# Double-buffered Q/K parts, a new instruction order for the attention batches on TensorE, ScalarE and VectorE, and a new spread of the scatter steps over the expert units

A Trainium2 kernel in raw Bass, reviewed for correctness before it was run.

## The reference

~~~python
import numpy as np
import jax
import jax.numpy as jnp
def _softmax(x, axis=-1):
    return jax.nn.softmax(x, axis=axis)
def _gelu(x):
    return jax.nn.gelu(x, approximate=True)
def _silu(x):
    return jax.nn.silu(x)
def _sigmoid(x):
    return jax.nn.sigmoid(x)
def _layernorm(x, axis=-1, eps=1e-05):
    m = jnp.mean(x, axis=axis, keepdims=True)
    v = jnp.var(x, axis=axis, keepdims=True)
    return (x - m) / jnp.sqrt(v + eps)
def _scatter_add(tgt, idx, src, axis=0):
    return tgt.at[idx].add(src)
def _segment_sum(src, seg, n):
    return jax.ops.segment_sum(src, seg, n)
kernel_name = 'mk_adj_ffn_d1_adj_r2_1f863c'
def setup_inputs(seed: int=0):
    np.random.seed(seed)
    _w = jnp.asarray
    def _rec_inputs():
        import jax
        import jax.numpy as jnp
        _gk = jax.random.key(seed)
        x = -0.0002928 + 1 * jax.random.normal(jax.random.fold_in(_gk, 1), (32, 256, 256), jnp.float32)
        _a = jax.random.bernoulli(jax.random.fold_in(_gk, 2), 0.0625, (256, 256))
        adj = _a.astype(jnp.int32)
        return (x, adj)
    x, adj = _rec_inputs()
    def _L0_gnn_setup():
        import jax, jax.numpy as jnp
        import numpy as np
        D_MODEL = 256
        NUM_HEADS = 8
        D_HEAD = D_MODEL // NUM_HEADS
        B, N = (4, 1024)
        key = jax.random.key(seed)
        ks = jax.random.split(key, 10)
        s = 1.0 / np.sqrt(D_MODEL)
        inp = {'h': jax.random.normal(ks[0], (B, N, D_MODEL), dtype=jnp.float32), 'adj': jax.random.randint(ks[1], (N, N), 0, 2, dtype=jnp.int32), 'Wq': jax.random.uniform(ks[2], (D_MODEL, D_MODEL), jnp.float32, -s, s), 'bq': jax.random.uniform(ks[3], (D_MODEL,), jnp.float32, -s, s), 'Wk': jax.random.uniform(ks[4], (D_MODEL, D_MODEL), jnp.float32, -s, s), 'bk': jax.random.uniform(ks[5], (D_MODEL,), jnp.float32, -s, s), 'Wv': jax.random.uniform(ks[6], (D_MODEL, D_MODEL), jnp.float32, -s, s), 'bv': jax.random.uniform(ks[7], (D_MODEL,), jnp.float32, -s, s), 'Wo': jax.random.uniform(ks[8], (D_MODEL, D_MODEL), jnp.float32, -s, s), 'bo': jax.random.uniform(ks[9], (D_MODEL,), jnp.float32, -s, s)}
        return inp
    _L0_gnn_all = _L0_gnn_setup()
    _L0_gnn_in = {k: v for k, v in _L0_gnn_all.items() if k in ('Wq', 'bq', 'Wk', 'bk', 'Wv', 'bv', 'Wo', 'bo')}
    del _L0_gnn_all
    def _L0_ffn_setup():
        import jax, jax.numpy as jnp
        import numpy as np
        NEXPERTS = 16
        key = jax.random.key(seed)
        k1, k2, k3, k4 = jax.random.split(key, 4)
        B, S, D = (4, 1024, 256)
        E, Sets, F = (16, 4, 32)
        scale = 0.02
        return {'x': jax.random.normal(k1, (B, S, D), dtype=jnp.float32), 'controller': jax.random.normal(k2, (D, E, Sets), dtype=jnp.float32) * scale, 'f1': jax.random.normal(k3, (D, E, Sets, F), dtype=jnp.float32) * scale, 'f2': jax.random.normal(k4, (E, Sets, F, D), dtype=jnp.float32) * scale}
    _L0_ffn_all = _L0_ffn_setup()
    _L0_ffn_in = {k: v for k, v in _L0_ffn_all.items() if k in ('controller', 'f1', 'f2')}
    del _L0_ffn_all
    return {'x': x, 'adj': adj, 'L0_gnn_Wq': _L0_gnn_in['Wq'], 'L0_gnn_bq': _L0_gnn_in['bq'], 'L0_gnn_Wk': _L0_gnn_in['Wk'], 'L0_gnn_bk': _L0_gnn_in['bk'], 'L0_gnn_Wv': _L0_gnn_in['Wv'], 'L0_gnn_bv': _L0_gnn_in['bv'], 'L0_gnn_Wo': _L0_gnn_in['Wo'], 'L0_gnn_bo': _L0_gnn_in['bo'], 'L0_ffn_controller': _L0_ffn_in['controller'], 'L0_ffn_f1': _L0_ffn_in['f1'], 'L0_ffn_f2': _L0_ffn_in['f2']}
def reference(x, adj, L0_gnn_Wq, L0_gnn_bq, L0_gnn_Wk, L0_gnn_bk, L0_gnn_Wv, L0_gnn_bv, L0_gnn_Wo, L0_gnn_bo, L0_ffn_controller, L0_ffn_f1, L0_ffn_f2):
    import jax
    import jax.numpy as jnp
    def _L0_gnn_ref(h, adj, Wq, bq, Wk, bk, Wv, bv, Wo, bo):
        import jax, jax.numpy as jnp
        import numpy as np
        D_MODEL = 256
        NUM_HEADS = 8
        D_HEAD = D_MODEL // NUM_HEADS
        B, N = (4, 1024)
        b, n, _ = h.shape
        def split_heads(x):
            return x.reshape(b, n, NUM_HEADS, D_HEAD).transpose(0, 2, 1, 3)
        q = split_heads(h @ Wq.T + bq)
        k = split_heads(h @ Wk.T + bk)
        v = split_heads(h @ Wv.T + bv)
        scale = 1.0 / np.sqrt(D_HEAD)
        scores = jnp.einsum('bhqd,bhkd->bhqk', q, k) * scale
        mask = (adj == 0)[None, None, :, :]
        scores = jnp.where(mask, -jnp.inf, scores)
        attn = jax.nn.softmax(scores, axis=-1)
        out = jnp.einsum('bhqk,bhkd->bhqd', attn, v)
        out = out.transpose(0, 2, 1, 3).reshape(b, n, D_MODEL)
        return out @ Wo.T + bo
    def _L0_ffn_ref(x, controller, f1, f2):
        import jax, jax.numpy as jnp
        import numpy as np
        NEXPERTS = 16
        B, S, D = x.shape
        t = NEXPERTS
        grouped = x.reshape(B, S // t, t, D)
        cont_logits = jnp.einsum('bgtd,des->bgtes', grouped, controller)
        tie = jnp.linspace(0.0, 1e-06, t, dtype=x.dtype).reshape(t, 1, 1)
        cont_logits = cont_logits + tie
        cont_perm = (cont_logits == jnp.max(cont_logits, axis=-3, keepdims=True)).astype(x.dtype)
        intermediate = jnp.einsum('bgtd,desf->bgtesf', grouped, f1)
        inner = jnp.einsum('bgtesf,bgtes->bgesf', intermediate, cont_perm)
        inner = jax.nn.relu(inner)
        inter2 = jnp.einsum('bgesf,esfd->bgesd', inner, f2)
        result = jnp.einsum('bgesd,bgtes->bgtd', inter2, cont_perm)
        return result.reshape(B, S, D)
    x = x + _L0_gnn_ref(_layernorm(x, axis=-1), adj, L0_gnn_Wq, L0_gnn_bq, L0_gnn_Wk, L0_gnn_bk, L0_gnn_Wv, L0_gnn_bv, L0_gnn_Wo, L0_gnn_bo)
    x = x + _L0_ffn_ref(_layernorm(x, axis=-1), L0_ffn_controller, L0_ffn_f1, L0_ffn_f2)
    return x
_drawn_inputs = setup_inputs
def setup_inputs(seed=0):
    import zlib
    import numpy as np
    out = dict(_drawn_inputs(seed))
    spreads = {}
    factors = {'L0_gnn_bq': 28.886, 'L0_gnn_bk': 64.0, 'L0_gnn_bv': 2.804}
    for name, (base, spread) in spreads.items():
        noise = np.random.default_rng([zlib.crc32(name.encode()), seed]).standard_normal(out[name].shape)
        drawn = base * np.exp(spread * noise) if base else spread * noise
        out[name] = jnp.asarray(drawn.astype(out[name].dtype))
    for name, factor in factors.items():
        out[name] = (out[name] * factor).astype(out[name].dtype)
    return out
~~~

## The kernel before

This version passed the check below.

Parts that the change does not touch are left out, as marked.

~~~python
from contextlib import ExitStack
import numpy as np
import concourse.bass as bass
from concourse import mybir
F32 = mybir.dt.float32
F32R = mybir.dt.float32r
BF16 = mybir.dt.bfloat16
I32 = mybir.dt.int32
ALU = mybir.AluOpType
ACT = mybir.ActivationFunctionType
AX = mybir.AxisListType
P = 128
HEADS = 8
EPS = 1e-5
MASKED = 3.0e38
HIGHEST = 3.4e38
T = 16
def gnn_moe_kernel(nc, x, adj, Wq, bq, Wk, bk, Wv, bv, Wo, bo, controller, f1, f2, out):
    B, N, D = x.shape
    DH = D // HEADS
    KT = D // P
    QT = N // P
    G = HEADS * DH // P
    HPG = P // DH
    PAIRS = HEADS // 2
    SCALE = float(1.0 / np.sqrt(DH))
    TILES = B * N // P
    ES = controller.shape[1] * controller.shape[2]
    F = f1.shape[3]
    CT = 16
    CHUNKS = TILES // CT
    UT = 4
    UNITS = CT // UT
    GPT = P // T
    CG = CT * GPT
    CP = CG // 2
    QUADS = ES // 4
    SLOTS = 4
    INNERS = 8
    PAIRS_OF_BANKS = 3
    assert D == 2 * P and N == 2 * P and DH == 32 and ES == 64 and F == 32 and CG == P and B % 4 == 0
    scratch = nc.dram_tensor("scratch", (CHUNKS * CG, ES * D), F32, kind="Internal").ap()
# ... lines 43 to 51 left out
    with ExitStack() as ctx:
        def sb(name, shape, dt=F32):
            return ctx.enter_context(nc.sbuf_tensor(name, shape, dt))
        def sem(name):
            return ctx.enter_context(nc.semaphore(name))
# ... lines 57 to 74 left out
        sums = sb("sums", [P, HEADS, QT])
        rsum = sb("rsum", [P, HEADS, QT])
        nanv = sb("nanv", [P, 2, QT])
        floor = (nc.sbuf_base + 31) // 32 * 32
        at = [floor]
        def place(name, shape, dt=F32):
            v = nc.alloc_sbuf_tensor_at(name, shape, dt, offset=at[0])
            at[0] += int(np.prod(shape[1:])) * (2 if dt == BF16 else 4)
            return v
        parts = place("parts", [P, 4, G, N], F32R)
        stack = place("stack", [P, 2, HPG, 2, G * N], F32R)
        PTs = place("PTs", [P, HEADS, QT * N])
        Ps = place("Ps", [P, 2, QT, 2, N])
        WT = place("WT", [P, 4, KT, D])
        Vs = place("Vs", [P, 2, QT, D])
        hT = place("hT", [P, KT, N])
        rexp = place("rexp", [P, QT, D])
        rbc = place("rbc", [P, G, N])
        hn = place("hn", [P, QT, D])
        OT = place("OT", [P, G, N])
        bob = place("bob", [P, 2, D])
        masks = place("masks", [P, QT, N])
        attention_end = at[0]
        bvx = Ps[:, 0, 0, :, 0:P]
# ... lines 99 to 102 left out
        XS = place("XS", [P, KT, ES, CG])
        h2 = place("h2", [P, 2, UT, D])
        h2T = place("h2T", [P, KT, UT * P])
        LT = h2T[:, 0, :]
        permT = place("permT", [P, CT * P])
        inner = h2T[:, :, :].rearrange("p k (b g) -> p (k b) g", g=CG)
        stage = place("stage", [P, SLOTS, 4, D])
        XRlast = nc.alloc_sbuf_tensor_at("XRlast", [P, CT, 4, D], F32, offset=floor)
        XR = stage
# ... lines 112 to 115 left out
        banks = ctx.enter_context(nc.psum_tensor("bank", [P, 8, 512], F32))
        bank = [banks[:, i, :] for i in range(8)]
        S = bank[0:3]
        PTb = bank[4:6]
        Ob = bank[6]
        M = (bank[7], bank[3])
# ... lines 122 to 171 left out
        block = ctx.enter_context(nc.Block())
        def in_loop(n):
            return not isinstance(n, int)
        def batches(eng, body):
            body(0, 0, False)
            body(1, 1, False)
            with eng.Fori(1, B // 2 - 2) as i:
                for par in range(2):
                    body(i * 2 + par, par, False)
            for b in range(B - 4, B):
                body(b, b % 2, b == B - 1)
        def xbatch(v, b):
            return v[:, b * QT:b * QT + QT, :] if isinstance(b, int) else v[:, bass.ds(b * QT, QT), :]
        def xtile(i):
            return X1[:, i, :] if isinstance(i, int) else X1[:, bass.ds(i, 1), :].rearrange("p o d -> p (o d)")
        def prev(b):
            return b - 1
        def s_bank(n):
            return S[n % 3]
        def copy_selected(copy, tile, hf):
            first = GPT * tile + 4 * hf
            return copy(XS[:, :, :, first:first + 4].rearrange("p k e (j two) -> p k e j two", two=2),
                        banks[:, 4 + 2 * hf:6 + 2 * hf, 0:2 * P].rearrange("p j (k two e) -> p k e j two", k=KT, two=2))
        def out_bank(s):
            return bank[(7, 0, 1, 2)[s % 4]]
        def first_bank(q, hf):
            return 4 + 2 * ((2 * q + hf) % PAIRS_OF_BANKS) if (2 * q + hf) % PAIRS_OF_BANKS < 2 else 2
        def products(q, hf):
            b = first_bank(q, hf)
            return stage[:, q % SLOTS, 2 * hf:2 * hf + 2, :], banks[:, b:b + 2, 0:D]
        def uses_of_slot(s):
            return (QUADS - s + SLOTS - 1) // SLOTS
        def relu_half(q):
            return QUADS // 2, q // 2
        @block.sync
        def _(sp):
            for k, W in enumerate((Wq, Wk, Wv, Wo)):
                sp.dma_start(wtmp[:, 2 * k:2 * k + 2, :], W.rearrange("(t p) i -> p t i", p=P)).then_inc(w_in, 16)
            sp.dma_start(adjs, adj.rearrange("(t p) k -> p t k", p=P)).then_inc(w_in, 16)
            def load_x(b, par):
                if in_loop(b) or (b - par) * 8 > 0:
                    sp.wait_ge(x_in[par], (b - par) * 8)
                sp.dma_start(xbatch(X1, b), xbatch(xt, b)).then_inc(x_in[par], 16)
            def stack_parts(b, par):
                sp.wait_ge(q_saved, b + 1)
                sp.wait_ge(k_saved, b + 1)
                for j in range(HPG):
                    src = parts[32 * j:32 * j + 32, :, :, :].rearrange("p s g n -> p s (g n)")
                    for r, chosen in enumerate((slice(0, 3, 2), slice(0, 4, 3), slice(1, 3, 1), slice(1, 4, 2))):
                        sp.dma_start(stack[32 * r:32 * r + 32, par, j, :, :].bitcast(F32), src[:, chosen, :].bitcast(F32))\
                            .then_inc(stacked[par][j // 2], 16)
            for b in range(4):
                load_x(b, b % 2)
            stack_parts(0, 0)
            stack_parts(1, 1)
            with sp.Fori(1, B // 2 - 1) as i:
                for par in range(2):
                    load_x(i * 2 + (2 + par), par)
                for par in range(2):
                    stack_parts(i * 2 + par, par)
            stack_parts(B - 2, 0)
            stack_parts(B - 1, 1)
            sp.dma_start(f1s[:, :, :, :], f1.rearrange("(t p) e s f -> p t (e s) f", p=P)).then_inc(ffn_in, 16)
            for half in range(2):
                sp.dma_start(ctl[:, :, half, :], controller.rearrange("(t p) e s -> p t (e s)", p=P)).then_inc(ffn_in, 16)
            sp.dma_start(f2s[:, :, :], f2.rearrange("e s f d -> (e s f) d").rearrange("(q p) d -> p q d", p=P))\
              .then_inc(ffn_in, 16)
            def move(c, q):
                n = c * QUADS + q
                sp.wait_ge(st_dve, n + 1)
                sp.wait_ge(st_act, n + 1)
                sp.dma_start(by_group(c, q), stage[:, q % SLOTS, :, :].rearrange("p j d -> p (j d)"))\
                    .then_inc(moved[q % SLOTS], 16)
            def gather(c, tile):
                if tile == 0:
                    for i, m in enumerate(moved):
                        sp.wait_ge(m, (c + 1) * uses_of_slot(i) * 16)
                elif tile >= SLOTS:
                    sp.wait_ge(sc_ready, c * (CT // 2) + tile // 2 - 1)
                sp.dma_start(XR[:, tile % SLOTS, :, :], by_expert(c, tile)).then_inc(gathered[tile % SLOTS], 16)
            def store(c, s):
                n = c * (CT // 2) + s
                sp.wait_ge(fin_done, n + 1)
                tiles = slice(2 * n, 2 * n + 2) if isinstance(n, int) else bass.ds(n * 2, 2)
                sp.dma_start(ot[:, tiles, :], X1[:, tiles, :]).then_inc(out_done, 16)
            with sp.Fori(0, CHUNKS - 1) as c:
                for q in range(QUADS):
# ... lines 259 to 268 left out
            for i, m in enumerate(moved):
                sp.wait_ge(m, CHUNKS * uses_of_slot(i) * 16)
            for i in range(4):
                rows = slice((CHUNKS - 1) * CG + 4 * GPT * i, (CHUNKS - 1) * CG + 4 * GPT * (i + 1))
# ... lines 273 to 275 left out
            for s in range(CT // 2):
                store(CHUNKS - 1, s)
            sp.wait_ge(out_done, CHUNKS * (CT // 2) * 16)
        @block.gpsimd
        def _(pool):
# ... lines 281 to 289 left out
            def add_bo(b, par, last):
                pool.wait_ge(ln_done, b + 1)
                xb = xbatch(X1, b)
                nc.gpsimd.tensor_tensor(xb, xb, bob[:, :, :], ALU.add).then_inc(bo_added, 1)
            batches(pool, add_bo)
            def keep(c, u):
# ... lines 296 to 307 left out
        def _(pe):
# ... lines 309 to 337 left out
            def q_project(b):
# ... lines 339 to 345 left out
                project(0, M[1], q_ready)
            def k_project(b):
                pe.wait_ge(hT_saved, b + 1)
                project(1, M[0], k_ready)
            def v_project(b):
                pe.wait_ge(k_saved, b + 1)
                for t in range(QT):
# ... lines 353 to 355 left out
                last.then_inc(v_ready, 1)
            def scores(b, par, n):
                pr, t = divmod(n, 2)
                if pr < 2 and t == 0:
                    pe.wait_ge(stacked[par][pr], 128 * (b // 2 + 1) if isinstance(b, int) else (b - par) * 64 + 128)
                before = n - 3 if n > 2 else (-2, -1, -3)[n]
                if in_loop(b) or b * 8 + before + 1 > 0:
                    pe.wait_ge(max_done, b * 8 + before + 1)
                for h in range(2):
                    g, j = divmod(2 * pr + h, HPG)
# ... lines 366 to 368 left out
                last.then_inc(s_ready, 1)
            def p_transpose(b, h):
                pr = h // 2
                if h % 2 == 0:
# ... lines 373 to 379 left out
                last.then_inc(pt_ready, 1)
            def pv(b, par, g):
                pe.wait_ge(pt_dve, b * 4 + 2 * g + 2)
                pe.wait_ge(pt_act, b * 4 + 2 * g + 2)
# ... lines 384 to 393 left out
                last.then_inc(pv_ready, 1)
            def r_transpose(b, last):
                pe.wait_ge(rexp_done, b + 1)
                if not last:
# ... lines 398 to 405 left out
                last.then_inc(rbc_ready, 1)
            def o_project(b):
                pe.wait_ge(onorm_done, b + 1)
                pe.wait_ge(rbc_saved, b + 1)
# ... lines 410 to 414 left out
            h_transpose(0)
            q_project(0)
            k_project(0)
            v_project(0)
            h_transpose(1)
            def batch(b, par, last):
                first = isinstance(b, int) and b == 0
                late = isinstance(b, int) and b >= B - 2
                scores(b, par, 0)
                if not last:
                    k_project(b + 1)
                if not first:
                    p_transpose(prev(b), 6)
                    p_transpose(prev(b), 7)
                scores(b, par, 1)
                if not last:
                    q_project(b + 1)
                scores(b, par, 2)
                if not first:
                    pv(prev(b), 1 - par, 1)
                p_transpose(b, 0)
                scores(b, par, 3)
                p_transpose(b, 1)
                scores(b, par, 4)
                scores(b, par, 5)
                if not last:
                    v_project(b + 1)
                if not first:
                    r_transpose(prev(b), last)
                p_transpose(b, 2)
                scores(b, par, 6)
                p_transpose(b, 3)
                scores(b, par, 7)
                if not late:
                    h_transpose(b + 2)
                if not first:
                    o_project(prev(b))
                pv(b, par, 0)
                p_transpose(b, 4)
                p_transpose(b, 5)
            batches(pe, batch)
            p_transpose(B - 1, 6)
            p_transpose(B - 1, 7)
            pv(B - 1, 1, 1)
            r_transpose(B - 1, True)
            o_project(B - 1)
            pe.wait_ge(ffn_in, 16 * 4)
            pe.wait_ge(zeroed, 1 + T)
            pe.wait_ge(res_done, B)
# ... lines 464 to 470 left out
            def logits(n):
                pe.wait_ge(h2T_saved, n + 1)
                if in_loop(n) or n > 0:
                    pe.wait_ge(perm_saved, n)
                for k in range(KT):
# ... lines 476 to 500 left out
            def expand(c, q):
                if q > 1:
                    per, before = relu_half(q - 2)
                    pe.wait_ge((in_act, in_dve)[q % 2], c * per + before + 1)
                for k in range(KT):
                    for j in range(4):
# ... lines 507 to 510 left out
            def contract(c, q):
                n = c * QUADS + q
                per, before = relu_half(q)
                pe.wait_ge((in_act, in_dve)[q % 2], c * per + before + 1)
                if q == 1:
                    if in_loop(c) or c > 0:
# ... lines 517 to 527 left out
            def scatter_last(s):
# ... lines 529 to 540 left out
                last.then_inc(sc_ready, 1)
            def scatter(c, s):
                n = c * (CT // 2) + s
                if s == 0:
# ... lines 545 to 549 left out
                    pe.wait_ge(gathered[tile % SLOTS], (c * (CT // SLOTS) + tile // SLOTS + 1) * 16)
                    for j in range(4):
                        pr = (2 * s + tt) * 4 + j
                        last = nc.tensor.matmul(bank[3][32 * j:32 * j + 32, tt * D:tt * D + D],
                                                permT[:, pr * 32:pr * 32 + 32], XR[:, tile % SLOTS, j, :],
                                                start=True, stop=True)
                last.then_inc(sc_ready, 1)
            def unit(c, u, front, back):
                n = c * UNITS + u + 1
                if back and u > 0:
                    scatter(c - 1, 2 * u)
                select(c, u, 0)
                if front:
                    unit_transpose(n, (u + 1) % 2)
                select(c, u, 1)
                if front:
                    logits(n)
                if back and u == 0:
                    scatter(c - 1, 0)
                select(c, u, 2)
                if back:
                    scatter(c - 1, 2 * u + 1)
                select(c, u, 3)
                if front:
                    one_hot_transpose(n, (u + 1) % 2)
            def experts(c):
                pe.wait_ge(sel_dve, (c + 1) * CT)
                pe.wait_ge(sel_act, (c + 1) * CT)
                expand(c, 0)
                for q in range(QUADS):
                    if q + 1 < QUADS:
                        expand(c, q + 1)
                    contract(c, q)
            unit_transpose(0, 0)
            logits(0)
# ... lines 585 to 587 left out
            experts(0)
            with pe.Fori(1, CHUNKS - 1) as c:
                for u in range(UNITS):
                    unit(c, u, True, True)
# ... lines 592 to 598 left out
        def _(act):
            for t, b in ((bqs, bq), (bks, bk), (bvs, bv)):
                act.dma_start(t[:, :], b.rearrange("(g p) -> p g", p=P), allow_slow_non_contiguous=True).then_inc(w_in, 16)
            act.dma_start(bob[:, :, :], bo.partition_broadcast(P).unsqueeze(1).broadcast_to([P, 2, D])).then_inc(w_in, 16)
            act.wait_ge(w_in, 16 * 9)
            nc.scalar.mul(bqs[:, :], bqs[:, :], -SCALE).then_inc(act_chain, 1)
            for k in range(4):
                act.wait_ge(wt_ready, k + 1)
                nc.scalar.mul(WT[:, k, :, :], bank[k][:, :], -SCALE if k == 0 else 1.0).then_inc(wt_saved, 1)
            act.wait_ge(act_chain, 1)
            def save_hT(b):
                act.wait_ge(hT_ready, b + 1)
                nc.scalar.copy(hT[:, :, :], M[0][:, :]).then_inc(hT_saved, 1)
            def apply_norm(b, par):
                c = QT * par
                act.wait_ge(root_done, b + 1)
                if in_loop(b) or b > 0:
                    act.wait_ge(hT_ready, b)
                for t in range(QT):
                    last = nc.scalar.activation(hn[:, t, :], xtile(b * QT + t), ACT.Identity,
                                                bias=shift[:, c + t:c + t + 1], scale=root[:, 1, c + t:c + t + 1])
                last.then_inc(ln_done, 1)
            def save_v(b, par):
                act.wait_ge(v_ready, b + 1)
                nc.scalar.copy(Vs[:, par, :, :], M[0][:, :].rearrange("p (t d) -> p t d", t=QT)).then_inc(v_saved, 1)
            def save_high(b, par, which, ready, bias, done):
                act.wait_ge(ready, b + 1)
                if which == 1 or isinstance(b, int) and b == 0:
                    for h in range(2):
                        if in_loop(b) or stacked_before(b, par) > 0:
                            act.wait_ge(stacked[1 - par][h], stacked_before(b, par))
                for g in range(G):
                    last = nc.scalar.activation(parts[:, 2 * which, g, :], M[1 - which][:, g * N:g * N + N], ACT.Identity,
                                                bias=bias[:, g:g + 1])
                last.then_inc(done, 1)
            def stacked_before(b, par):
                return 128 * ((b + 1) // 2) if isinstance(b, int) else (b + par) * 64
            def save_q(b, par):
                save_high(b, par, 0, q_ready, bqs, q_high)
            def save_k(b, par):
                save_high(b, par, 1, k_ready, bks, k_high)
            def exps(b, n):
                pr, t = divmod(n, 2)
                if n == 0:
                    if in_loop(b) or b > 0:
                        act.wait_ge(rexp_done, b)
                act.wait_ge(max_done, b * 8 + n + 1)
                for h in range(2):
                    last = nc.scalar.activation(Ps[:, pr % 2, t, h, :], Ps[:, pr % 2, t, h, :],
                                                ACT.Exp, bias=nmax[:, pr % 2, t, h:h + 1], scale=-1.0,
                                                accum_out=sums[:, 2 * pr + h, t:t + 1])
                last.then_inc(exp_done, 1)
            def save_pt(b, h):
                act.wait_ge(pt_ready, b * 8 + h + 1)
                if in_loop(b) or 2 * b + h // 4 - 1 > 0:
                    act.wait_ge(pv_ready, 2 * b + h // 4 - 1)
                nc.scalar.copy(PTs[:, h, :], PTb[h % 2][:, :]).then_inc(pt_act, 1)
            def save_rbc(b):
                act.wait_ge(rbc_ready, b + 1)
                nc.scalar.copy(rbc[:, :, :], M[1][:, :]).then_inc(rbc_saved, 1)
            apply_norm(0, 0)
            save_hT(0)
            save_q(0, 0)
            save_k(0, 0)
            save_v(0, 0)
            apply_norm(1, 1)
            save_hT(1)
            def batch(b, par, last):
                first = isinstance(b, int) and b == 0
                late = isinstance(b, int) and b >= B - 2
                if not last:
                    save_k(b + 1, 1 - par)
                if not first:
                    save_pt(prev(b), 7)
                exps(b, 0)
                exps(b, 1)
                if not last:
                    save_q(b + 1, 1 - par)
                if not late:
                    apply_norm(b + 2, par)
                exps(b, 2)
                exps(b, 3)
                save_pt(b, 1)
                if not last:
                    save_v(b + 1, 1 - par)
                if not first:
                    save_rbc(prev(b))
                exps(b, 4)
                save_pt(b, 3)
                exps(b, 5)
                if not late:
                    save_hT(b + 2)
                exps(b, 6)
                exps(b, 7)
                save_pt(b, 5)
            batches(act, batch)
            save_pt(B - 1, 7)
            save_rbc(B - 1)
            def save_h2T(n):
                act.wait_ge(h2T_ready, n + 1)
                if in_loop(n) or n > 0:
                    act.wait_ge(perm_done, n)
                for k in range(KT):
                    last = nc.scalar.copy(h2T[:, k, :], bank[k][:, :])
                last.then_inc(h2T_saved, 1)
            def save_one_hot(n, par):
                act.wait_ge(pbt_ready, n + 1)
                nc.scalar.copy(permR[:, par, :], bank[2][:, :]).then_inc(perm_saved, 1)
            def save_selected(c, u, t):
                act.wait_ge(sel_ready, c * CT + u * UT + t + 1)
                copy_selected(nc.scalar.copy, u * UT + t, 1).then_inc(sel_act, 1)
            def unit(c, u, front):
# ... lines 711 to 719 left out
            def experts(c):
                def save_inner(q):
                    act.wait_ge(in_ready, c * QUADS + q + 1)
                    if q >= INNERS:
                        act.wait_ge(f2_ready, (c * QUADS + q - INNERS) * 2 + 2)
                    nc.scalar.activation(inner[:, q % INNERS, :], bank[q % 2][:, 0:CG], ACT.Relu).then_inc(in_act, 1)
                save_inner(0)
                for q in range(QUADS):
                    if q + 1 < QUADS and (q + 1) % 2 == 0:
                        save_inner(q + 1)
                    act.wait_ge(f2_ready, (c * QUADS + q) * 2 + 2)
                    s = q % SLOTS
                    if in_loop(c) or c * uses_of_slot(s) + q // SLOTS > 0:
                        act.wait_ge(moved[s], (c * uses_of_slot(s) + q // SLOTS) * 16)
                    nc.scalar.copy(*products(q, 1)).then_inc(st_act, 1)
            act.wait_ge(zeroed, 1 + T)
            save_h2T(0)
            save_one_hot(0, 0)
# ... lines 738 to 748 left out
        def _(dve):
# ... lines 750 to 762 left out
            nc.vector.tensor_tensor(bob[:, :, :], bob[:, :, :],
                                    bank[4][:, 0:D].unsqueeze(1).broadcast_to([P, 2, D]), ALU.add).then_inc(bias_done, 1)
            def mark(ins):
                chain[1] += 1
# ... lines 767 to 769 left out
            def root_step(i, n, variance):
                X, Y, A, C = (root[:, j, 0:n] for j in range(4))
# ... lines 772 to 781 left out
            ROOT_STEPS = 11
# ... lines 783 to 785 left out
            def sums_of(b):
                for half in range(2):
                    dve.wait_ge(x_in[half], (b // 2) * 16 + 16 if isinstance(b, int) else b * 8 + 16)
                mark(nc.vector.memset(newt[:, :], 0.0))
                for t in range(2 * QT):
# ... lines 791 to 798 left out
            def step(i, b):
                chain_wait()
                if i == 1:
                    if in_loop(b) or b > 0:
                        dve.wait_ge(ln_done, b)
                if i < ROOT_STEPS:
                    mark(root_step(i, 2 * QT, mv[:, :, 1]))
                else:
                    nc.vector.scalar_tensor_tensor(shift[:, :], mv[:, :, 0], -1.0, root[:, 1, 0:2 * QT], ALU.mult, ALU.mult)\
                        .then_inc(root_done, 2)
            def save_low(b, which, g):
                if g == 0:
                    dve.wait_ge((q_high, k_high)[which], b + 1)
                low = nc.vector.scalar_tensor_tensor(parts[:, 2 * which + 1, g, :], M[1 - which][:, g * N:g * N + N],
                                                     (bqs, bks)[which][:, g:g + 1],
                                                     parts[:, 2 * which, g, :].bitcast(F32), ALU.add, ALU.subtract)
                if g == G - 1:
                    low.then_inc((q_saved, k_saved)[which], 1)
            def maximum(b, n, between=None):
                pr, t = divmod(n, 2)
                if t == 0:
                    if in_loop(b) or b * 8 + (2 * pr - 2) > 0:
                        dve.wait_ge(pt_ready, b * 8 + (2 * pr - 2))
                dve.wait_ge(s_ready, b * 8 + n + 1)
                nc.vector.memset(gate[:, n:n + 1], 0.0)
                for h in range(2):
                    last = nc.vector.tensor_tensor_reduce(
                        out=Ps[:, pr % 2, t, h, :], in0=s_bank(n)[:, h * N:h * N + N], in1=masks[:, t, :],
                        scale=1.0, scalar=HIGHEST, op0=ALU.add, op1=ALU.min, accum_out=nmax[:, pr % 2, t, h:h + 1])
                    if h == 0 and between is not None:
                        between()
                last.then_inc(max_done, 1)
            def save_pt(b, h):
                dve.wait_ge(pt_ready, b * 8 + h + 1)
                if in_loop(b) or 2 * b + h // 4 - 1 > 0:
                    dve.wait_ge(pv_ready, 2 * b + h // 4 - 1)
                nc.vector.tensor_copy(PTs[:, h, :], PTb[h % 2][:, :]).then_inc(pt_dve, 1)
# ... lines 836 to 849 left out
            def residual(b):
                dve.wait_ge(wo_ready, b + 1)
                dve.wait_ge(bo_added, b + 1)
                xb = xbatch(X1, b)
                nc.vector.tensor_tensor(xb, xb, M[1][:, :].rearrange("p (t d) -> p t d", t=QT), ALU.add)\
                    .then_inc(res_done, 1)
            def sums_of_result(b):
# ... lines 857 to 861 left out
            def keep_statistics(b):
                chain_wait()
                tiles = slice(b * QT, b * QT + QT) if isinstance(b, int) else bass.ds(b * QT, QT)
                nc.vector.tensor_copy(mv2[:, tiles, :], mvr[:, :, :])
            sums_of(0)
            mean_variance(mv, 2 * QT)
            for i in range(ROOT_STEPS + 1):
                step(i, 0)
            for which in range(2):
                for g in range(G):
                    save_low(0, which, g)
            sums_of(2)
            mean_variance(mv, 2 * QT)
            for i in range(ROOT_STEPS + 1):
                step(i, 2)
            before = chain[1]
            FRONT = 3 + ROOT_STEPS
            BACK = 3
            PAIR = FRONT + 2 * BACK
            assert PAIR % 2 == 0
            def batch(b, par, last):
                first = isinstance(b, int) and b == 0
                ahead = par == 1 and (in_loop(b) or b + 4 < B)
                def norm_step(i):
                    if ahead:
                        step(i, b + 3)
                chain[0], chain[1] = (before if first else
                                      (b - par) * (PAIR // 2) + (before - BACK + 1 + par * BACK)), 0
                if isinstance(b, int) and b >= B - 2:
                    chain[0] -= FRONT
                maximum(b, 0)
                maximum(b, 1)
                if not first:
                    save_pt(prev(b), 6)
                if not last:
                    save_low(b + 1, 1, 0)
                    save_low(b + 1, 1, 1)
                maximum(b, 2)
                if not last:
                    save_low(b + 1, 0, 0)
                    save_low(b + 1, 0, 1)
                maximum(b, 3)
                save_pt(b, 0)
                maximum(b, 4)
                if ahead:
                    sums_of(b + 3)
                    mean_variance(mv, 2 * QT)
                maximum(b, 5, lambda: norm_step(0))
                norm_step(1)
                if not first:
                    normalise(prev(b))
                norm_step(2)
                maximum(b, 6, lambda: norm_step(3))
                norm_step(4)
                save_pt(b, 2)
                norm_step(5)
                maximum(b, 7, lambda: norm_step(6))
                norm_step(7)
                if not first:
                    residual(prev(b))
                norm_step(8)
                save_pt(b, 4)
                norm_step(9)
                if not first:
                    sums_of_result(prev(b))
                    norm_step(10)
                    mean_variance(mvr, QT)
                    norm_step(11)
                    keep_statistics(prev(b))
                reciprocals(b)
            batches(dve, batch)
            chain[0], chain[1] = chain[0] + chain[1], 0
            save_pt(B - 1, 6)
            normalise(B - 1)
            residual(B - 1)
            sums_of_result(B - 1)
            mean_variance(mvr, QT)
# ... lines 939 to 943 left out
            def norm_unit(n, par):
                if in_loop(n) or n * UT - UT > 0:
                    dve.wait_ge(sel_ready, n * UT - UT)
                for t in range(UT):
                    tile = n * UT + t
                    if isinstance(n, int):
                        mean, r = mv2[:, tile, 0:1], root[:, 1, tile:tile + 1]
                    else:
                        mean = mv2[:, bass.ds(tile, 1), 0:1].rearrange("p a b -> p (a b)")
                        r = root[:, 1, bass.ds(tile, 1)]
# ... lines 954 to 961 left out
            def one_hot(n, par):
                if in_loop(n) or n - 1 > 0:
                    dve.wait_ge(kept, n - 1)
                for half in range(2):
                    r = slice(64 * half, 64 * half + 64)
                    def own(v):
                        return v.rearrange("p (c two t) -> p c two t", two=2, t=T)[:, :, half, :]
                    top = gmax[r, :].rearrange("p (c two) -> p c two", two=2)[:, :, half:half + 1]
                    last = nc.vector.tensor_tensor(own(one[r, par, :]), own(LT[r, :]),
# ... lines 971 to 975 left out
            def in_last(c):
                return isinstance(c, int) and c == CHUNKS - 1
            def finish(c, s):
                n = c * (CT // 2) + s
                dve.wait_ge(sc_ready, n + 1)
                xb = X1[:, 2 * n:2 * n + 2, :] if isinstance(n, int) else X1[:, bass.ds(n * 2, 2), :]
                product = out_bank(s) if in_last(c) else bank[3]
                nc.vector.tensor_tensor(xb, xb, product[:, :].rearrange("p (t d) -> p t d", t=2), ALU.add)\
                    .then_inc(fin_done, 1)
            def unit(c, u, front, back):
                n = c * UNITS + u + 1
                chain[0], chain[1] = (n - 1) * 2 + base + 2, 0
                if front:
                    norm_unit(n, (u + 1) % 2)
                save_selected(c, u, 0)
                save_selected(c, u, 1)
                if back:
                    finish(c - 1, 2 * u)
                if front:
                    tied_logits(n)
                save_selected(c, u, 2)
                if front:
                    one_hot(n, (u + 1) % 2)
                if back:
                    finish(c - 1, 2 * u + 1)
                save_selected(c, u, 3)
            def experts(c):
                def save_inner(q):
                    dve.wait_ge(in_ready, c * QUADS + q + 1)
                    if q >= INNERS:
                        dve.wait_ge(f2_ready, (c * QUADS + q - INNERS) * 2 + 2)
                    nc.vector.tensor_scalar(inner[:, q % INNERS, :], bank[q % 2][:, 0:CG], 0.0, None, ALU.max)\
                        .then_inc(in_dve, 1)
                for q in range(QUADS):
                    if q + 1 < QUADS and (q + 1) % 2 == 1:
                        save_inner(q + 1)
                    dve.wait_ge(f2_ready, (c * QUADS + q) * 2 + 1)
                    s = q % SLOTS
                    if in_loop(c) or c * uses_of_slot(s) + q // SLOTS > 0:
                        dve.wait_ge(moved[s], (c * uses_of_slot(s) + q // SLOTS) * 16)
                    nc.vector.tensor_copy(*products(q, 0)).then_inc(st_dve, 1)
# ... lines 1017 to 1023 left out
            experts(0)
            with dve.Fori(1, CHUNKS - 1) as c:
                for u in range(UNITS):
                    unit(c, u, True, True)
# ... lines 1028 to 1034 left out
_INS = ['x', 'adj', 'L0_gnn_Wq', 'L0_gnn_bq', 'L0_gnn_Wk', 'L0_gnn_bk', 'L0_gnn_Wv', 'L0_gnn_bv', 'L0_gnn_Wo',
        'L0_gnn_bo', 'L0_ffn_controller', 'L0_ffn_f1', 'L0_ffn_f2']
def kernel(**inputs):
# ... lines 1038 to 1041 left out
    for name in _INS:
        a = np.ascontiguousarray(inputs[name])
        arrays[f"in_{name}"] = a
        args.append(nc.dram_tensor(f"in_{name}", a.shape, mybir.dt.from_np(a.dtype), kind="ExternalInput").ap())
    shape = inputs['x'].shape
    args.append(nc.dram_tensor("out_0", shape, F32, kind="ExternalOutput").ap())
# ... lines 1048 to 1051 left out
~~~

## The change

The change gives `parts` two slots by batch parity, so that splitting Q and K for the next batch no longer waits for the previous batch's stacking DMAs. It reorders the per-batch work on TensorE, ScalarE and VectorE so that projections, norm steps and transposes fill the gaps between score tiles, and it preloads six batches of x. In the expert phase a table `scatters(u)` spreads the eight scatter steps over units 1 to 3, giving the gathers more time to land.

~~~diff
--- before.py
+++ after.py
@@ -80,9 +80,9 @@
         def place(name, shape, dt=F32):
             v = nc.alloc_sbuf_tensor_at(name, shape, dt, offset=at[0])
             at[0] += int(np.prod(shape[1:])) * (2 if dt == BF16 else 4)
             return v
-        parts = place("parts", [P, 4, G, N], F32R)
+        parts = place("parts", [P, 2, 4, G, N], F32R)
         stack = place("stack", [P, 2, HPG, 2, G * N], F32R)
         PTs = place("PTs", [P, HEADS, QT * N])
         Ps = place("Ps", [P, 2, QT, 2, N])
         WT = place("WT", [P, 4, KT, D])
@@ -193,8 +193,10 @@
             return copy(XS[:, :, :, first:first + 4].rearrange("p k e (j two) -> p k e j two", two=2),
                         banks[:, 4 + 2 * hf:6 + 2 * hf, 0:2 * P].rearrange("p j (k two e) -> p k e j two", k=KT, two=2))
         def out_bank(s):
             return bank[(7, 0, 1, 2)[s % 4]]
+        def scatters(u):
+            return (((), (), (), ()), ((0,), (1,), (), (2,)), ((), (3,), (4,), ()), ((5,), (), (6,), (7,)))[u]
         def first_bank(q, hf):
             return 4 + 2 * ((2 * q + hf) % PAIRS_OF_BANKS) if (2 * q + hf) % PAIRS_OF_BANKS < 2 else 2
         def products(q, hf):
             b = first_bank(q, hf)
@@ -215,23 +217,23 @@
             def stack_parts(b, par):
                 sp.wait_ge(q_saved, b + 1)
                 sp.wait_ge(k_saved, b + 1)
                 for j in range(HPG):
-                    src = parts[32 * j:32 * j + 32, :, :, :].rearrange("p s g n -> p s (g n)")
+                    src = parts[32 * j:32 * j + 32, par, :, :, :].rearrange("p s g n -> p s (g n)")
                     for r, chosen in enumerate((slice(0, 3, 2), slice(0, 4, 3), slice(1, 3, 1), slice(1, 4, 2))):
                         sp.dma_start(stack[32 * r:32 * r + 32, par, j, :, :].bitcast(F32), src[:, chosen, :].bitcast(F32))\
                             .then_inc(stacked[par][j // 2], 16)
-            for b in range(4):
+            for b in range(6):
                 load_x(b, b % 2)
             stack_parts(0, 0)
             stack_parts(1, 1)
-            with sp.Fori(1, B // 2 - 1) as i:
+            with sp.Fori(1, B // 2 - 2) as i:
                 for par in range(2):
-                    load_x(i * 2 + (2 + par), par)
+                    load_x(i * 2 + (4 + par), par)
                 for par in range(2):
                     stack_parts(i * 2 + par, par)
-            stack_parts(B - 2, 0)
-            stack_parts(B - 1, 1)
+            for b in range(B - 4, B):
+                stack_parts(b, b % 2)
             sp.dma_start(f1s[:, :, :, :], f1.rearrange("(t p) e s f -> p t (e s) f", p=P)).then_inc(ffn_in, 16)
             for half in range(2):
                 sp.dma_start(ctl[:, :, half, :], controller.rearrange("(t p) e s -> p t (e s)", p=P)).then_inc(ffn_in, 16)
             sp.dma_start(f2s[:, :, :], f2.rearrange("e s f d -> (e s f) d").rearrange("(q p) d -> p q d", p=P))\
@@ -420,39 +422,39 @@
             def batch(b, par, last):
                 first = isinstance(b, int) and b == 0
                 late = isinstance(b, int) and b >= B - 2
                 scores(b, par, 0)
-                if not last:
-                    k_project(b + 1)
                 if not first:
                     p_transpose(prev(b), 6)
                     p_transpose(prev(b), 7)
+                if not last:
+                    k_project(b + 1)
                 scores(b, par, 1)
                 if not last:
                     q_project(b + 1)
                 scores(b, par, 2)
+                scores(b, par, 3)
+                if not last:
+                    v_project(b + 1)
+                scores(b, par, 4)
+                p_transpose(b, 0)
+                if not first:
+                    r_transpose(prev(b), last)
+                p_transpose(b, 1)
                 if not first:
                     pv(prev(b), 1 - par, 1)
-                p_transpose(b, 0)
-                scores(b, par, 3)
-                p_transpose(b, 1)
-                scores(b, par, 4)
+                p_transpose(b, 2)
                 scores(b, par, 5)
-                if not last:
-                    v_project(b + 1)
+                p_transpose(b, 3)
+                scores(b, par, 6)
+                scores(b, par, 7)
                 if not first:
-                    r_transpose(prev(b), last)
-                p_transpose(b, 2)
-                scores(b, par, 6)
-                p_transpose(b, 3)
-                scores(b, par, 7)
+                    o_project(prev(b))
+                p_transpose(b, 4)
+                p_transpose(b, 5)
+                pv(b, par, 0)
                 if not late:
                     h_transpose(b + 2)
-                if not first:
-                    o_project(prev(b))
-                pv(b, par, 0)
-                p_transpose(b, 4)
-                p_transpose(b, 5)
             batches(pe, batch)
             p_transpose(B - 1, 6)
             p_transpose(B - 1, 7)
             pv(B - 1, 1, 1)
@@ -555,24 +557,27 @@
                                                 start=True, stop=True)
                 last.then_inc(sc_ready, 1)
             def unit(c, u, front, back):
                 n = c * UNITS + u + 1
-                if back and u > 0:
-                    scatter(c - 1, 2 * u)
+                before, amid, after, end = scatters(u) if back else ((),) * 4
+                for p in before:
+                    scatter(c - 1, p)
                 select(c, u, 0)
                 if front:
                     unit_transpose(n, (u + 1) % 2)
                 select(c, u, 1)
+                for p in amid:
+                    scatter(c - 1, p)
                 if front:
                     logits(n)
-                if back and u == 0:
-                    scatter(c - 1, 0)
                 select(c, u, 2)
-                if back:
-                    scatter(c - 1, 2 * u + 1)
+                for p in after:
+                    scatter(c - 1, p)
                 select(c, u, 3)
                 if front:
                     one_hot_transpose(n, (u + 1) % 2)
+                for p in end:
+                    scatter(c - 1, p)
             def experts(c):
                 pe.wait_ge(sel_dve, (c + 1) * CT)
                 pe.wait_ge(sel_act, (c + 1) * CT)
                 expand(c, 0)
@@ -624,16 +629,14 @@
             def save_high(b, par, which, ready, bias, done):
                 act.wait_ge(ready, b + 1)
                 if which == 1 or isinstance(b, int) and b == 0:
                     for h in range(2):
-                        if in_loop(b) or stacked_before(b, par) > 0:
-                            act.wait_ge(stacked[1 - par][h], stacked_before(b, par))
+                        if in_loop(b) or b > 1:
+                            act.wait_ge(stacked[par][h], 128 * (b // 2) if isinstance(b, int) else (b - par) * 64)
                 for g in range(G):
-                    last = nc.scalar.activation(parts[:, 2 * which, g, :], M[1 - which][:, g * N:g * N + N], ACT.Identity,
+                    last = nc.scalar.activation(parts[:, par, 2 * which, g, :], M[1 - which][:, g * N:g * N + N], ACT.Identity,
                                                 bias=bias[:, g:g + 1])
                 last.then_inc(done, 1)
-            def stacked_before(b, par):
-                return 128 * ((b + 1) // 2) if isinstance(b, int) else (b + par) * 64
             def save_q(b, par):
                 save_high(b, par, 0, q_ready, bqs, q_high)
             def save_k(b, par):
                 save_high(b, par, 1, k_ready, bks, k_high)
@@ -665,33 +668,33 @@
             save_hT(1)
             def batch(b, par, last):
                 first = isinstance(b, int) and b == 0
                 late = isinstance(b, int) and b >= B - 2
+                if not late:
+                    apply_norm(b + 2, par)
+                exps(b, 0)
                 if not last:
                     save_k(b + 1, 1 - par)
                 if not first:
                     save_pt(prev(b), 7)
-                exps(b, 0)
-                exps(b, 1)
                 if not last:
                     save_q(b + 1, 1 - par)
-                if not late:
-                    apply_norm(b + 2, par)
+                exps(b, 1)
                 exps(b, 2)
                 exps(b, 3)
+                if not first:
+                    save_rbc(prev(b))
                 save_pt(b, 1)
+                exps(b, 4)
                 if not last:
                     save_v(b + 1, 1 - par)
-                if not first:
-                    save_rbc(prev(b))
-                exps(b, 4)
+                exps(b, 5)
                 save_pt(b, 3)
-                exps(b, 5)
-                if not late:
-                    save_hT(b + 2)
                 exps(b, 6)
                 exps(b, 7)
                 save_pt(b, 5)
+                if not late:
+                    save_hT(b + 2)
             batches(act, batch)
             save_pt(B - 1, 7)
             save_rbc(B - 1)
             def save_h2T(n):
@@ -805,14 +808,14 @@
                     mark(root_step(i, 2 * QT, mv[:, :, 1]))
                 else:
                     nc.vector.scalar_tensor_tensor(shift[:, :], mv[:, :, 0], -1.0, root[:, 1, 0:2 * QT], ALU.mult, ALU.mult)\
                         .then_inc(root_done, 2)
-            def save_low(b, which, g):
+            def save_low(b, par, which, g):
                 if g == 0:
                     dve.wait_ge((q_high, k_high)[which], b + 1)
-                low = nc.vector.scalar_tensor_tensor(parts[:, 2 * which + 1, g, :], M[1 - which][:, g * N:g * N + N],
+                low = nc.vector.scalar_tensor_tensor(parts[:, par, 2 * which + 1, g, :], M[1 - which][:, g * N:g * N + N],
                                                      (bqs, bks)[which][:, g:g + 1],
-                                                     parts[:, 2 * which, g, :].bitcast(F32), ALU.add, ALU.subtract)
+                                                     parts[:, par, 2 * which, g, :].bitcast(F32), ALU.add, ALU.subtract)
                 if g == G - 1:
                     low.then_inc((q_saved, k_saved)[which], 1)
             def maximum(b, n, between=None):
                 pr, t = divmod(n, 2)
@@ -868,9 +871,9 @@
             for i in range(ROOT_STEPS + 1):
                 step(i, 0)
             for which in range(2):
                 for g in range(G):
-                    save_low(0, which, g)
+                    save_low(0, 0, which, g)
             sums_of(2)
             mean_variance(mv, 2 * QT)
             for i in range(ROOT_STEPS + 1):
                 step(i, 2)
@@ -889,45 +892,44 @@
                                       (b - par) * (PAIR // 2) + (before - BACK + 1 + par * BACK)), 0
                 if isinstance(b, int) and b >= B - 2:
                     chain[0] -= FRONT
                 maximum(b, 0)
-                maximum(b, 1)
-                if not first:
-                    save_pt(prev(b), 6)
-                if not last:
-                    save_low(b + 1, 1, 0)
-                    save_low(b + 1, 1, 1)
-                maximum(b, 2)
-                if not last:
-                    save_low(b + 1, 0, 0)
-                    save_low(b + 1, 0, 1)
-                maximum(b, 3)
-                save_pt(b, 0)
-                maximum(b, 4)
                 if ahead:
                     sums_of(b + 3)
                     mean_variance(mv, 2 * QT)
-                maximum(b, 5, lambda: norm_step(0))
-                norm_step(1)
+                maximum(b, 1, lambda: norm_step(0))
+                if not last:
+                    save_low(b + 1, 1 - par, 1, 0)
+                    norm_step(1)
+                    save_low(b + 1, 1 - par, 1, 1)
+                if not first:
+                    save_pt(prev(b), 6)
+                norm_step(2)
+                maximum(b, 2, lambda: norm_step(3))
+                norm_step(4)
+                if not last:
+                    save_low(b + 1, 1 - par, 0, 0)
+                    norm_step(5)
+                    save_low(b + 1, 1 - par, 0, 1)
+                norm_step(6)
+                maximum(b, 3, lambda: norm_step(7))
+                norm_step(8)
+                save_pt(b, 0)
+                norm_step(9)
+                maximum(b, 4, lambda: norm_step(10))
+                norm_step(11)
                 if not first:
                     normalise(prev(b))
-                norm_step(2)
-                maximum(b, 6, lambda: norm_step(3))
-                norm_step(4)
+                maximum(b, 5)
+                maximum(b, 6)
                 save_pt(b, 2)
-                norm_step(5)
-                maximum(b, 7, lambda: norm_step(6))
-                norm_step(7)
+                maximum(b, 7)
                 if not first:
                     residual(prev(b))
-                norm_step(8)
                 save_pt(b, 4)
-                norm_step(9)
                 if not first:
                     sums_of_result(prev(b))
-                    norm_step(10)
                     mean_variance(mvr, QT)
-                    norm_step(11)
                     keep_statistics(prev(b))
                 reciprocals(b)
             batches(dve, batch)
             chain[0], chain[1] = chain[0] + chain[1], 0
@@ -986,20 +988,25 @@
                 n = c * UNITS + u + 1
                 chain[0], chain[1] = (n - 1) * 2 + base + 2, 0
                 if front:
                     norm_unit(n, (u + 1) % 2)
+                before, amid, after, end = scatters(u) if back else ((),) * 4
                 save_selected(c, u, 0)
+                for p in before:
+                    finish(c - 1, p)
                 save_selected(c, u, 1)
-                if back:
-                    finish(c - 1, 2 * u)
+                for p in amid:
+                    finish(c - 1, p)
                 if front:
                     tied_logits(n)
                 save_selected(c, u, 2)
                 if front:
                     one_hot(n, (u + 1) % 2)
-                if back:
-                    finish(c - 1, 2 * u + 1)
+                for p in after:
+                    finish(c - 1, p)
                 save_selected(c, u, 3)
+                for p in end:
+                    finish(c - 1, p)
             def experts(c):
                 def save_inner(q):
                     dve.wait_ge(in_ready, c * QUADS + q + 1)
                     if q >= INNERS:
~~~

## The check

The check is the build for the chip, then a run in the instruction-level simulator with its race detector on. The run must end, and the outputs must be finite and agree with the reference within bounds. The ways it can end:

A. it passes
B. a data race: two accesses to the same memory (SBUF, PSUM or DRAM) that nothing orders, a PSUM bank conflict among them
C. a semaphore race: a wait that different increments can meet, or an increment or clear that is not ordered with a wait and can change what the wait sees
D. deadlock or hang: instructions wait on each other for ever, whether the build finds the cycle, the simulator stops, or the run times out
E. NaN or inf turns up in an output or on the way
F. wrong values: finite, but they differ from the reference by more than the check allows
G. a read of memory that was never written or still holds another tile's data, or an access out of bounds
H. the build refuses the kernel: no space, an operand or instruction that the hardware rules do not allow, or a check of the builder such as low-precision accumulation
I. the chip stops the program with an error

## The review, before the run

**`parts`, two slots.** `save_high` now waits `stacked[par][h]` for `128 * (b // 2)`. Each batch adds 2 j × 4 r × 16 = 128 to each of its semaphores, so this means that batch b−2's stacking is complete. The in-loop form `(b - par) * 64` gives the same number. `save_q` follows `save_k` in ACT order, and `save_low` is ordered through `q_high`/`k_high`. Safe.

**Loads.** Batches 0..5 are preloaded. `Fori(1, 14)` loads 6..31 and stacks 2..27, and the tail stacks 28..31. The earlier `sums_of(b + 3)` at b=1 needs 48 on each `x_in`, which loads 0, 2, 4 and 1, 3, 5 supply. Safe.

**Space.** The visible attention buffers grow from 90 to 98 KiB, while XS through `stage` take 100 KiB. If the second layout restarts at `floor`, as `XRlast` suggests, the peak does not move. The new overlays (h2 on Ps, h2T and permT on WT and Vs, `stage` on hT, rexp, rbc and hn) are written only after `residual(B - 1)`, or behind PE's `res_done` wait. Some placement lines are hidden, so a small risk remains.

**PSUM.** M[0] still goes k, v, hT and M[1] still goes q, rbc, o, with the same semaphores. Ob is written by pv(b−1,1) before `normalise(b−1)` and by pv(b,0) after it. S rotates by three, unchanged.

**Deadlock, attention.** `maximum(b,4)` needs `pt_ready` 8b+2, so PE must get through scores 4, p_transpose 0, r_transpose(b−1) and p_transpose 1. Those need `rexp_done` from the previous batch, plus `q_saved`, exps 0 and 1 and earlier saves, all issued before `maximum(b,4)`. `maximum(b,6)` needs p_transpose 3, which PE issues before scores 6. `step(1, b+3)` needs `ln_done` b+3, and `apply_norm(b+2)` is now first on ACT. No cycle found.

**Chain counts.** Marks per batch are unchanged, and `chain_wait` uses the running total. Safe.

**Scatters.** Each of 0..7 appears once and in order, and PE and DVE use the same table. Each scatter finds the previous `finish` earlier in DVE order. `one_hot` waits for `kept` n−1. If `keep` waits for its own unit's two scatters, those precede the matching logits in every unit. Safe as far as visible.

**`Vs`, the place deserving least trust.** It has two slots by batch parity. In batch b, `save_v(b + 1, 1 - par)` overwrites slot 1−par, and `pv(prev(b), 1 - par, 1)` reads that same slot for heads 4..7. `save_v` waits only `act.wait_ge(v_ready, b + 1)`.

In the old PE order, pv(b−1,1) stood after scores 2 and `v_project(b + 1)` after scores 5. So `v_ready` also proved that the read was over.

In the new PE order, `v_project(b + 1)` stands after scores 3. The sequence scores 4, p_transpose 0, r_transpose, p_transpose 1 follows, and only then pv(b−1,1). `v_ready` no longer covers the read.

Other chains into ACT before `save_v`:
- `save_rbc(b−1)` waits `rbc_ready`; r_transpose precedes pv(b−1,1).
- `save_pt(b,1)` waits `pt_ready` 8b+2 and `pv_ready` 2b−1. The first is p_transpose 1, just before pv(b−1,1). The second is pv(b−1,0). The needed value is 2b.
- `exps(b,4)` waits `max_done` 8b+5. DVE has by then seen only s_ready 4, `pt_ready` 8b+2 and `pv_ready` 2b−1; `normalise(prev(b))` comes after `maximum(b,4)`.

None reaches `pv_ready` 2b. Per the Trainium skill's overview page, engines run independently and only semaphores order them. The write of `Vs[:, 1 - par]` and PE's read of it are therefore unordered. The first case is b=1: `save_v(2, 0)` against `pv(0, 0, 1)`.

In practice PE probably issues pv right after p_transpose 1, well before ACT finishes `save_pt` and two Exp activations. Values would then likely be right, but a detector that follows semaphore order should report the pair.

Other same-slot pairs stay ordered: PTs by the `pv_ready` waits, hT by `hT_ready` after v_project, rexp by `wo_ready`.

Chances: A 8%, B 78%, C 1%, D 4%, E 1%, F 3%, G 1%, H 3%, I 1%.

Forecast: B.

## The result

The version failed with a data race.

~~~text
RaceCondition: Single-core race (core 0)
WRITE(Vs_54) without proper synchronization with prior op READ(Vs_54) which is PE instruction #145, but this WRITE is only synchronized with PE instructions through #144.
Prior Instruction I-1089 :  PE Matmult wait:S[pt_act]>=4 out=[dt.float32@bank_set+3328:[[4096, 32], [1, 256]]] in=[dt.float32@PTs_51_set+2048:[[4096, 128], [1, 256]], dt.float32@Vs_54_set+128:[[1024, 128], [1, 32]]] start_tensor_calc=True stop_tensor_calc=False tile_size=(128, 32) tile_position=(0, 0) 
Current Instruction I-3949 : ACT TensorCopy wait:S[v_ready]>=3 out=[dt.float32@Vs_54_set:[[1024, 128], [1, 512]]] in=[dt.float32@bank_set+3584:[[4096, 128], [1, 512]]]  update:S[v_saved]++1
~~~

## The repair

A later version passed the same check. Against the failing version:

~~~diff
--- before.py
+++ after.py
@@ -619,18 +619,20 @@
                 act.wait_ge(root_done, b + 1)
                 if in_loop(b) or b > 0:
                     act.wait_ge(hT_ready, b)
                 for t in range(QT):
                     last = nc.scalar.activation(hn[:, t, :], xtile(b * QT + t), ACT.Identity,
                                                 bias=shift[:, c + t:c + t + 1], scale=root[:, 1, c + t:c + t + 1])
                 last.then_inc(ln_done, 1)
             def save_v(b, par):
                 act.wait_ge(v_ready, b + 1)
+                if in_loop(b) or b > 1:
+                    act.wait_ge(pv_ready, 2 * b - 2)
                 nc.scalar.copy(Vs[:, par, :, :], M[0][:, :].rearrange("p (t d) -> p t d", t=QT)).then_inc(v_saved, 1)
             def save_high(b, par, which, ready, bias, done):
                 act.wait_ge(ready, b + 1)
                 if which == 1 or isinstance(b, int) and b == 0:
                     for h in range(2):
                         if in_loop(b) or b > 1:
                             act.wait_ge(stacked[par][h], 128 * (b // 2) if isinstance(b, int) else (b - par) * 64)
                 for g in range(G):
                     last = nc.scalar.activation(parts[:, par, 2 * which, g, :], M[1 - which][:, g * N:g * N + N], ACT.Identity,
~~~

## Why

**The fault.** `Vs` has two slots by batch parity. The later matmuls of a batch, `pv(prev(b), 1 - par, 1)`, read slot 1−par of batch b−1. In the same trip ACT runs `save_v(b + 1, 1 - par)`, which overwrites that slot with V of batch b+1. In the failing version `save_v` waits only on `act.wait_ge(v_ready, b + 1)`.

**Why it held before.** In the earlier PE order, `pv(prev(b), 1 - par, 1)` stood after `scores(b, par, 2)` and `v_project(b + 1)` after `scores(b, par, 5)`. TensorE completes its matmuls in program order, so the increment of `v_ready` also meant that the read of the old slot was over. No wait named that dependency; the code order carried it.

**What the change did.** `v_project(b + 1)` moved up to follow `scores(b, par, 3)`. `pv(prev(b), 1 - par, 1)` moved down to follow `p_transpose(b, 1)`. The increment of `v_ready` now comes before the read and proves nothing about it.

**The message, counted out.**
- The write waits `v_ready>=3`, so b+1 = 3 and it is `save_v(2, 0)`. Its source `bank_set+3584` is 7 × 512, which is `M[0]`, and its output is slot 0 of `Vs`.
- The read waits `pt_act>=4`. With `b * 4 + 2 * g + 2`, b=0 and g=1 give 4, so it belongs to `pv(0, 0, 1)`, which PE issues in batch 1.
- The offsets agree. `PTs_51_set+2048` is head 4 (4 × 512), `Vs_54_set+128` is column 128 of slot 0 (4 × 32), and `bank_set+3328` is 6 × 512 + 256, the second half of `Ob`.

In batch 1 ACT reaches `save_v(2, 0)` after `save_pt(1, 1)`. That call waits `pt_ready` 8·1+2 = 10, which is `p_transpose(1, 1)`, the step just ahead of `pv(0, 0, 1)` on PE. It also waits `pv_ready` 2·1+0−1 = 1, which is only `pv(0, 0, 0)`. The value needed is 2. This fits the tool's wording: the read is PE instruction #145 and the write is ordered only through #144. The print does not say which instruction #144 is.

**The repair.** It adds two lines to `save_v`: `if in_loop(b) or b > 1:` and `act.wait_ge(pv_ready, 2 * b - 2)`. Each batch raises `pv_ready` by two, in PE order `pv(b, ·, 0)` then `pv(b, ·, 1)`. After `pv(b−2, ·, 1)` the count is 2(b−2)+2 = 2b−2, and that is the last reader of the slot about to be overwritten. For b=2 the wait is for 2. The guard leaves out b=0 and b=1, whose slots have no earlier reader.

This is a cure: it puts a real order between the last read and the write. The wait does not close a cycle, since the repaired version ran to its end.

The rest of the change stayed as it was: the two slots of `parts`, the preload of six batches, the new orders on TensorE, ScalarE and VectorE and the `scatters` table. The repaired version passed with them, so none of them needed altering for this check.

**Not settled.** Putting `v_project(b + 1)` back behind `pv` should also restore the order, but it is not run. Whether the simulated values were wrong in the failing version is not shown, because the detector stopped first.

## On a chip

The hazard is real on a chip too, because the skill's overview page says that engines run in parallel and are ordered only by semaphores: were ACT to arrive first, heads 4 to 7 of one batch would be multiplied by V of the batch two later, giving finite wrong values. By the code, ACT still has a copy, a wait on `maximum(b, 4)` and two Exp activations between `p_transpose(b, 1)` and the overwrite, so PE would probably win. No chip run is shown.

## The review in hindsight

The review named the right letter and the right pair, down to the first case: "`save_v(2, 0)` against `pv(0, 0, 1)`".

The step that decided it was to ask what `v_ready` used to prove besides its own meaning. It set the old and new places of `v_project(b + 1)` and `pv(prev(b), 1 - par, 1)` in PE order side by side and saw that they had changed places.

It then did not stop at the missing wait. It followed three other chains into ACT ahead of `save_v` (`save_rbc`, `save_pt(b,1)`, `exps(b,4)`) and showed that the highest `pv_ready` they reach is 2b−1 where 2b is needed. The repair's `2 * b - 2` inside `save_v(b)` is the same number for `save_v(b + 1)`.

It also kept likely timing apart from order: "Values would then likely be right, but a detector that follows semaphore order should report the pair." No real flaw shows in the part that decided the result.

## What to carry to other kernels

When instructions are reordered on one engine, list for each semaphore increment which earlier reads on that engine it also vouched for, because a wait can protect a buffer that its name does not mention. For every slot that is used again, find its last reader in the new order and check that the overwriter waits, directly or through a chain, for a count that covers that reader. Work the count out with a real batch number: here a chain reached 1 where 2 was needed. A comfortable margin in time is not an order.
